# A change to a kernel

A Trainium2 kernel in raw Bass. Each change is traced through the code before it is run; then its result is given, and at the end why.

## The inputs

From the reference program:

~~~python
kernel_name = 'mk_metaformer_d1_conv_nhwc768_r4_41262d'
~~~

The reference program's inputs, by name, type and shape:

~~~text
x: float32 [4, 32, 32, 192]
L0_conv_Wq: float32 [192, 192]
L0_conv_bq: float32 [192]
L0_conv_Wk: float32 [192, 192]
L0_conv_bk: float32 [192]
L0_conv_Wv: float32 [192, 192]
L0_conv_bv: float32 [192]
L0_conv_Wp: float32 [192, 192]
L0_conv_bp: float32 [192]
L0_conv_rel_h: float32 [63, 16]
L0_conv_rel_w: float32 [63, 16]
L0_ffn_w1: float32 [768, 192]
L0_ffn_b1: float32 [768]
L0_ffn_alpha_w1: float32 [768]
L0_ffn_alpha_a1: float32 [192]
L0_ffn_w2: float32 [192, 768]
L0_ffn_b2: float32 [192]
L0_ffn_alpha_w2: float32 [192]
L0_ffn_alpha_a2: float32 [768]
~~~

## The kernel

This version passes the check below. Parts that the changes do not touch are left out, as marked.

~~~python
from contextlib import ExitStack
import concourse.bass as bass
from concourse import mybir
F32 = mybir.dt.float32
F16 = mybir.dt.float16
BF16 = mybir.dt.bfloat16
ALU = mybir.AluOpType
ACT = mybir.ActivationFunctionType
AX_X = mybir.AxisListType.X
P = 128
BATCH, GRID, C = 4, 32, 192
SEQ = GRID * GRID
TOKENS = BATCH * SEQ
NH = 12
HD = C // NH
QUAD = 4
NQUAD = NH // QUAD
# ... lines 18 to 20 left out
HALF = C // 2
GROUP = 512
TILES = GROUP // P
GROUPS = TOKENS // GROUP
HID = 768
# ... lines 26 to 31 stand in the diff
def need(eng, sem, value):
    if not isinstance(value, int) or value > 0:
        eng.wait_ge(sem, value)
class Group:
    def __init__(self, it, s):
        self.it, self.s, self.n = it, s, it * 2 + s
        self.first = isinstance(it, int) and self.n == 0
        self.last = isinstance(it, int) and self.n == GROUPS - 1
    def after(self, k):
        return Group(self.it + (self.s + k) // 2, (self.s + k) % 2)
# ... lines 42 to 50 left out
class Phase:
    def __init__(self, nc, name):
        self.nc, self.name, self.stack = nc, name, ExitStack()
# ... lines 54 to 58 left out
    def sb(self, name, shape, dt):
        return self.stack.enter_context(self.nc.sbuf_tensor(f"{self.name}_{name}", shape, dt))
    def ps(self, name, shape, dt):
        return self.stack.enter_context(self.nc.psum_tensor(f"{self.name}_{name}", shape, dt))
    def sem(self, name):
        return self.stack.enter_context(self.nc.semaphore(f"{self.name}_{name}"))
# ... lines 65 to 72 left out
class Keep:
    def __init__(self, nc, stack, name):
        self.nc, self.stack, self.name = nc, stack, name
    sb, sem = Phase.sb, Phase.sem
class Operands(Keep):
# ... lines 78 to 84 left out
    def __init__(self, nc, stack, kept, qk_dram, v_dram, bias_dram):
        super().__init__(nc, stack, "op")
        self.qk_dram, self.v_dram, self.bias_dram = qk_dram, v_dram, bias_dram
        self.mix_q = [kept] + [self.sb(f"mix_q{i}", [P, self.VARIANTS, QUAD, SEQ], F16) for i in (1, 2)]
        self.mix_k = [self.sb(f"mix_k{i}", [P, QUAD, SEQ], F16) for i in range(3)]
        self.v_u = [self.sb(f"v_u{i}", [P, KT, QUAD, SLOT], F32) for i in range(3)]
        self.ident = self.sb("ident", [P, P], F32)
        self.sum_pick = self.sb("sum_pick", [P, QUAD], F32)
        self.consts, self.const_step, self.hot_out = self.sem("consts"), self.sem("const_step"), self.sem("hot_out")
        self.loaded = [self.sem(f"loaded{i}") for i in range(3)]
        early, late = (m[:, :, :, :].rearrange("p v j t -> p (v j t)") for m in self.mix_q[1:])
        tokens = BATCH * SEQ
        self.q_parts = [early[:, i * tokens:(i + 1) * tokens].rearrange("p (b t) -> p b t", b=BATCH) for i in range(NQUAD)]
        self.row_table = early[:, NQUAD * tokens:NQUAD * tokens + 2 * GRID * P]
# ... lines 99 to 104 stand in the diff
        make_identity(pool, self.ident, const_step, consts)
        pool.memset(sum_pick[:, :], 0.0).then_inc(const_step, 1)
        pool.memset(hot_a[:, :], 0.0).then_inc(const_step, 1)
# ... lines 108 to 120 left out
        for tile, at, n, pattern in marks:
# ... lines 122 to 125 left out
        for i in range(3):
            for part in range(2):
                for at, hot, n in ((self.A_AT + part * BLK, hot_a, BLK), (self.B_AT + part * (BLK - 1), hot_b, BLK - 1)):
                    pool.dma_start(self.mix_k[i][at:at + n, :, :], hot[0:n, :].unsqueeze(1).to_broadcast([n, QUAD, SEQ])).then_inc(self.hot_out, 16)
            pool.dma_start(self.mix_k[i][self.MAX_ROW:P, :, :], ones[:, :].unsqueeze(1).to_broadcast([2, QUAD, SEQ])).then_inc(self.hot_out, 16)
        pool.wait_ge(self.hot_out, 16 * 15)
        pool.nop().then_inc(consts, 1)
    def load_qkv(self, sp, image, i):
        def q_or_k(which, part):
            chunk, half = ((which, i), (2, which))[i == 2]
            src = self.qk_dram[bass.ds(image, 1), chunk, part, half * QC:(half + 1) * QC, :]
            return src.rearrange("b (d j) t -> (b d) (j t)", d=HD)
        for r, part in enumerate((0, 0, 1, 1)):
            src = q_or_k(0, part).unsqueeze(1).to_broadcast([HD, self.VARIANTS, QUAD * SEQ])
            sp.dma_start(self.mix_q[i][r * HD:(r + 1) * HD, :, :, :].rearrange("p v j t -> p v (j t)"), src).then_inc(self.loaded[i], 16)
        for r, part in enumerate((0, 1, 0, 1)):
            sp.dma_start(self.mix_k[i][r * HD:(r + 1) * HD, :, :].rearrange("p j t -> p (j t)"), q_or_k(1, part)).then_inc(self.loaded[i], 16)
        sp.dma_start(self.v_u[i][:, :, :, :].rearrange("p k h e -> p k (h e)"),
                     self.v_dram[bass.ds(image, 1), :, :, i * QUAD * SLOT:(i + 1) * QUAD * SLOT].rearrange("b p k e -> (b p) k e")).then_inc(self.loaded[i], 16)
    def load_bias(self, sp, u, i):
# ... lines 146 to 148 left out
        for part in range(2):
            for at, n, fill in ((self.A_AT + part * BLK, BLK, a_parts), (self.B_AT + part * (BLK - 1), BLK - 1, b_parts)):
                for variant, t, first in fill:
                    src = self.bias_dram[bass.ds(u, 1), part, t, first * QUAD:(first + n) * QUAD, :]
                    src = src.rearrange("u (r j) q -> (u r) (j q)", j=QUAD)
                    if fill is a_parts and variant == 3:
                        sp.dma_start(self.mix_q[i][at:at + n, 3:5, :, :].rearrange("p v j t -> p v (j t)"),
                                     src.unsqueeze(1).to_broadcast([n, 2, QUAD * SEQ])).then_inc(self.loaded[i], 16)
                        continue
                    sp.dma_start(self.mix_q[i][at:at + n, variant, :, :].rearrange("p j t -> p (j t)"), src).then_inc(self.loaded[i], 16)
class FfnInputs(Keep):
    N_PARAMS = 3 + NH
    def __init__(self, nc, stack, area, x, wp, bp, b1, b2, att_dram):
        super().__init__(nc, stack, "fi")
        self.wp, self.bp, self.b1, self.b2, self.att_dram = wp, bp, b1, b2, att_dram
        self.x_v = x.rearrange("(n t p) c -> n p t c", t=TILES, p=P)
        self.wp_sb = self.sb("wp_sb", [P, NQUAD, C], F32)
        area, x_len, att_len = area[:, :, :, :].bitcast(F32).rearrange("p v j t -> p (v j t)"), TILES * C, NQUAD * GROUP
        self.x_in = [area[:, s * x_len:(s + 1) * x_len].rearrange("p (t c) -> p t c", c=C) for s in range(2)]
        self.att = [area[:, 2 * x_len + s * att_len:2 * x_len + (s + 1) * att_len].rearrange("p (g t) -> p g t", t=GROUP) for s in range(2)]
        rest = area[:, 2 * (x_len + att_len):]
        self.bp_row, self.b2_row, self.b1_sb = rest[:, 0:C], rest[:, C:2 * C], rest[:, 2 * C:2 * C + HT]
        self.params_in, self.wp_zeroed = self.sem("params_in"), self.sem("wp_zeroed")
        self.x_loaded = [self.sem(f"x_loaded{s}") for s in range(2)]
        self.att_loaded = [self.sem(f"att_loaded{s}") for s in range(2)]
    def clear(self, pool):
        pool.memset(self.wp_sb[:, :, :], 0.0).then_inc(self.wp_zeroed, 1)
    def load_biases(self, sp):
        for dst, src in ((self.bp_row, self.bp.partition_broadcast(P)), (self.b2_row, self.b2.partition_broadcast(P)), (self.b1_sb, self.b1)):
            sp.dma_start(dst[:, :], src).then_inc(self.params_in, 16)
    def load_wp(self, sp):
        sp.wait_ge(self.wp_zeroed, 1)
        for quad in range(NQUAD):
            for head in range(QUAD):
                r = (quad * QUAD + head) * HD
                sp.dma_start(self.wp_sb[head * SLOT:head * SLOT + HD, quad, :], self.wp[r:r + HD, :]).then_inc(self.params_in, 16)
# ... lines 185 to 193 stand in the diff
        self.own2 = self.sb("own2", [P, P // QUAD, QUAD], F32)
        self.own = self.sb("own", [P, QUAD], F32)
        self.mask_step, self.rel_in, self.own_made = (self.sem(n) for n in ("mask_step", "rel_in", "own_made"))
    def make_mask(self, pool):
        own2, mask_step = self.own2, self.mask_step
        pool.memset(own2[:, :, :], 0.0).then_inc(mask_step, 1)
        pool.wait_ge(mask_step, 1)
        pool.affine_select(out=own2[:, :, :], in_=own2[:, :, :], compare_op=ALU.not_equal, fill=1.0, base=0,
                           pattern=[[-QUAD, P // QUAD], [-1, QUAD]], channel_multiplier=1).then_inc(mask_step, 1)
    def load(self, sp):
        for t, src in enumerate((self.rel_h, self.rel_w)):
            for part in range(2):
                sp.dma_start(self.rel_rows[t][part * QC:(part + 1) * QC, :], src.unsqueeze(1).to_broadcast([HD, QUAD, REL])).then_inc(self.rel_in, 16)
    def make(self, dve):
        own, own2 = self.own, self.own2
        dve.wait_ge(self.mask_step, 2)
        dve.tensor_reduce(own[:, :], own2[:, :, :].rearrange("p a j -> p j a"), AX_X, ALU.add).then_inc(self.own_made, 1)
        dve.wait_ge(self.rel_in, 16 * 4)
# ... lines 212 to 219 stand in the diff
        w_v = ph.sb("w_v", [HALF, 2, C], F32)
        b_qk = ph.sb("b_qk", [P, 3], F32)
        s_qk = ph.sb("s_qk", [P, 3], F32)
# ... lines 223 to 237 stand in the diff
        qk_ps = [ph.ps(f"qk_ps{c}", [P, GROUP], F32) for c in range(3)]
        v_ps = ph.ps("v_ps", [P, TILES, 256], F32)
        weights_in = ph.sem("weights_in")
        zeroed, ident_made, consts_made, pool_consts = (ph.sem(n) for n in ("zeroed", "ident_made", "consts_made", "pool_consts"))
        x_loaded = [ph.sem(f"x_loaded{s}") for s in range(2)]
        stored = [ph.sem(f"stored{s}") for s in range(2)]
        stats_done, aggr_done, eps_done, pow_done = (ph.sem(n) for n in ("stats_done", "aggr_done", "eps_done", "pow_done"))
        newton, xn_done, xt_ready, t_done = (ph.sem(n) for n in ("newton", "xn_done", "xt_ready", "t_done"))
        qk_done, v_done, f32_done, hi_done, lo_done, v_out = (
            ph.sem(n) for n in ("qk_done", "v_done", "f32_done", "hi_done", "lo_done", "v_out"))
# ... lines 248 to 251 left out
        def _(sp):
            def load(g):
                sp.dma_start(x_in[g.s][:, :, :], x_v[bass.ds(g.n, 1), :, :, :].rearrange("n p t c -> (n p) t c")).then_inc(x_loaded[g.s], 16)
# ... lines 255 to 258 left out
            for w, b, at in ((wq, bq, 0), (wk, bk, QC)):
                sp.dma_start(w_qk[:, :, 2, at:at + QC], w[:, P:C].rearrange("(h p) c -> p h c", h=2)).then_inc(weights_in, 16)
                sp.dma_start(b_qk[at:at + QC, 2:3], b[P:C].rearrange("(p o) -> p o", o=1)).then_inc(weights_in, 16)
            for b, q0 in ((bq, 0), (bk, 1)):
                sp.dma_start(b_qk[:, q0:q0 + 1], b[0:P].rearrange("(p o) -> p o", o=1)).then_inc(weights_in, 16)
# ... lines 264 to 269 stand in the diff
                    load(g.after(2))
                image = g.it
                for c in range(3):
# ... lines 273 to 276 left out
                    for half, quad in (((0, 0), (1, 1)), (), ((0, 2),))[c]:
                        for part in range(2):
                            sp.dma_start(ops.q_parts[quad][part * QC:(part + 1) * QC, bass.ds(image, 1), g.s * GROUP:(g.s + 1) * GROUP],
                                         parts[g.s][half * QC:(half + 1) * QC, c, part:part + 1, :]).then_inc(stored[g.s], 16)
# ... lines 281 to 287 left out
        def _(pool):
# ... lines 289 to 298 left out
            tables.make_mask(pool)
            def emit(g):
                if not g.last:
                    inverse_std(g.after(1))
                for c in range(3):
# ... lines 304 to 309 stand in the diff
            def normalise(g):
                x_g, st, mv, rs = x_in[g.s], stats[g.s], meanvar[g.s], rstd[g.s]
# ... lines 312 to 322 left out
                dve.tensor_tensor(r1, r0, r0, ALU.mult).then_inc(newton, 1)
                dve.wait_ge(newton, g.n * 3 + 1)
                dve.scalar_tensor_tensor(out=r2, in0=r1, scalar=-0.5, in1=var_eps[g.s][:, :], op0=ALU.mult, op1=ALU.mult).then_inc(newton, 1)
                dve.wait_ge(newton, g.n * 3 + 2)
                dve.scalar_tensor_tensor(out=r1, in0=r2, scalar=1.5, in1=r0, op0=ALU.add, op1=ALU.mult).then_inc(newton, 1)
# ... lines 328 to 334 left out
            dve.memset(s_qk[:, 1:2], HD ** -0.5).then_inc(consts_made, 1)
            dve.memset(s_qk[QC:P, 2:3], HD ** -0.5).then_inc(consts_made, 1)
# ... lines 337 to 342 stand in the diff
                if not g.last:
                    normalise(g.after(1))
                need(dve, lo_done, (g.n - 1) * 3)
                for c in range(3):
                    dve.wait_ge(qk_done, g.n * 3 + c + 1)
                    dve.tensor_scalar(full[g.s][:, c, :], qk_ps[c][:, :], b_qk[:, c:c + 1], s_qk[:, c:c + 1], ALU.add, ALU.mult).then_inc(f32_done, 1)
                dve.wait_ge(v_done, g.n + 1)
                need(dve, stored[g.s], g.it * (16 * per_group))
                for t in range(TILES):
# ... lines 352 to 359 stand in the diff
                act.wait_ge(t_done, g.n + 1)
                need(act, v_done, g.n - 1)
                act.activation(x_t[g.s][:, :, :], t_ps[0:HALF, :, :], ACT.Copy).then_inc(xt_ready, 1)
            take_turned(FIRST)
            def emit(g):
                need(act, stored[g.s], g.it * (16 * per_group))
                for c in range(3):
                    act.wait_ge(f32_done, g.n * 3 + c + 1)
# ... lines 368 to 373 stand in the diff
            def turn(g):
                pe.wait_ge(xn_done, g.n + 1)
                need(pe, xt_ready, g.n)
# ... lines 377 to 380 left out
            pe.wait_ge(ident_made, 1)
            turn(FIRST)
            pe.wait_ge(weights_in, 16 * n_weights)
            def emit(g):
# ... lines 385 to 392 left out
                need(pe, v_out, g.n)
                for t in range(TILES):
                    for h in range(2):
                        last = pe.matmul(v_ps[:, t, 0:C], x_t[g.s][:, h, t * P:(t + 1) * P], w_v[:, h, :], start=(h == 0), stop=(h == 1))
# ... lines 397 to 448 stand in the diff
            sp.wait_ge(stored[0], 32 * NQUAD)
        @block.tensor
        def _(pe):
            for i, (quad, t) in enumerate(work):
# ... lines 453 to 466 stand in the diff
            prep.turn(pe, 1)
        def spots(i, t, ch):
            half, first = divmod(ch * PER, BLK)
            for other in range(2):
                places = []
                for part in range(2):
                    st = stage[i % 2][:, part, :, :].rearrange("p b (R C r c) -> p b R C r c", R=2, C=2, r=BLK)
                    if t == 0:
                        places.append(st[:, :, half, other, first:first + PER, :].rearrange("p b r c -> p r b c"))
                    else:
                        places.append(st[:, :, other, half, :, first:first + PER].rearrange("p b r c -> p c b r"))
                yield b_ps[(i * chunks + ch) % RING][:, :, :, other * BLK:(other + 1) * BLK], places[0], places[1]
# ... lines 479 to 488 stand in the diff
                    act.wait_ge(mm_done, k + 1)
                    for value, hi, lo in spots(i, t, ch):
                        last = act.activation(hi, value, ACT.Copy)
                    last.then_inc(hi_done, 1)
# ... lines 493 to 503 stand in the diff
                    for value, hi, lo in spots(i, t, ch):
                        last = dve.tensor_tensor(lo, value, hi, ALU.subtract)
                    last.then_inc(lo_done, 1)
                if i == 0:
                    prep.scales(dve)
# ... lines 509 to 511 left out
def phase_attention(nc, ops, ffn_in, max_dram, out_dram):
    STEPS = 2 * KT
    LAG = 2
    PRING = 4
    PIECES = QUAD * KT * 2
    PER_STEP = PIECES // STEPS
    LEAD = 3
    RING = 3
    with Phase(nc, "at") as ph:
        mix_q, mix_k, v_u, ident, sum_pick = ops.mix_q, ops.mix_k, ops.v_u, ops.ident, ops.sum_pick
# ... lines 522 to 537 left out
        scores_done, exp_done, pv_done = (ph.sem(n) for n in ("scores_done", "exp_done", "pv_done"))
        piece_done, reduced = ph.sem("piece_done"), ph.sem("reduced")
        max_done, max_turned, neg_hi, neg_done = (ph.sem(n) for n in ("max_done", "max_turned", "neg_hi", "neg_done"))
        o_out, sums_done, inv_done, wide_done, spread_done, norm_done = (
            ph.sem(n) for n in ("o_out", "sums_done", "inv_done", "wide_done", "spread_done", "norm_done"))
        o_stored = [ph.sem(f"o_stored{i}") for i in range(2)]
        block = ph.block()
        class Unit:
            def __init__(self, u, image, static):
                self.u, self.image, self.buf = u, image, static % 3
                self.quad = static % NQUAD
                self.turn = image
                self.first, self.last = isinstance(u, int) and u == 0, isinstance(u, int) and u == UNITS - 1
            def after(self, k):
                static = self.buf + k
                return Unit(self.u + k, self.image + static // 3, static)
# ... lines 554 to 561 left out
        def pieces(n):
            at = PIECES // 2 + (LEAD + n) * PER_STEP
            return list(range(at, at + PER_STEP))
        TURN_AT = {1: STEPS // 2 - LEAD, 0: STEPS - LEAD}
# ... lines 566 to 572 stand in the diff
            def take(*use):
                bank_of[use] = free.pop(0)
# ... lines 575 to 588 stand in the diff
                    if n == SUMS_AT[k]:
                        take("half", 1 - k)
                    if n == SPREAD_AT[k]:
                        free.append(bank_of["half", 1 - k])
# ... lines 593 to 610 left out
        def _(sp):
            def load(unit):
                ops.load_qkv(sp, unit.image, unit.buf)
                ops.load_bias(sp, unit.u, unit.buf)
            def load_max(unit, half):
                sp.wait_ge(neg_done, unit.u * 2 + half + 1)
                sp.dma_start(max_dram[half].rearrange("h r p -> r h p"), neg_max[half][:, :, :]).then_inc(neg_out[half], 16)
                sp.wait_ge(neg_out[half], (unit.u + 1) * 16)
                for variant in range(ops.VARIANTS):
                    sp.dma_start(mix_q[unit.buf][MAX_ROW:P, variant, :, half * GROUP:(half + 1) * GROUP],
                                 max_dram[half].rearrange("h (j t) p -> h j (t p)", j=QUAD)
                                 ).then_inc((max_spread if variant else max_loaded)[half], 16)
            def store(unit, half):
                sp.wait_ge(norm_done, unit.u * 2 + half + 1)
                dst = out_dram[bass.ds(unit.image * 2 + half, 1), :, unit.quad, :].rearrange("n p t -> (n p) t")
                sp.dma_start(dst, o_n[half][:, :]).then_inc(o_stored[half], 16)
            ops.load_qkv(sp, 0, 1)
            sp.wait_ge(ops.last_stored, 32 * NQUAD)
            ops.load_bias(sp, 1, 1)
# ... lines 630 to 641 stand in the diff
            each_unit(sp, emit)
            sp.wait_ge(o_stored[0], 16 * UNITS)
            sp.wait_ge(o_stored[1], 16 * (UNITS - 1))
            ffn_in.load_biases(sp)
            ffn_in.load(sp, FIRST)
# ... lines 647 to 651 left out
        def _(pe):
# ... lines 653 to 668 left out
            def scores(unit, n, j):
                half, kt = n // KT, TILE_ORDER[n % KT]
                pair = j // 2
                step = unit.u * STEPS + n
# ... lines 673 to 679 left out
            def weigh(unit, n):
                half, at = divmod(n, KT)
                kt = TILE_ORDER[at]
                step = unit.u * STEPS + n
                pe.wait_ge(exp_done, step * 2 + 2)
# ... lines 685 to 704 left out
            pe.wait_ge(consts, 3)
            pe.wait_ge(loaded[0], 16 * N_LOADS)
# ... lines 707 to 713 stand in the diff
                for n in range(STEPS):
                    if n % KT == 0:
                        pe.wait_ge(max_loaded[n // KT], (unit.u + 1) * 16)
                    if n % KT == 2:
                        pe.wait_ge(max_spread[n // KT], (unit.u + 1) * (16 * (ops.VARIANTS - 1)))
                    todo = [at for at in pieces(n) if at < PIECES or not unit.last]
                    if PIECES in todo:
                        pe.wait_ge(loaded[nxt.buf], (nxt.turn + 1) * (16 * N_LOADS))
                    for j in range(QUAD):
                        for at in todo[BEFORE[j]:BEFORE[j + 1]]:
# ... lines 724 to 730 stand in the diff
                    if n >= LAG:
                        weigh(unit, n - LAG)
                    elif not unit.first:
                        weigh(unit.after(-1), STEPS + n - LAG)
                    for at in todo[AFTER:]:
# ... lines 736 to 748 left out
        def _(act):
            def exps(unit, n):
                step = unit.u * STEPS + n
                need(act, pv_done, step - PRING + 1)
                for pair in range(2):
                    act.wait_ge(scores_done, step * 2 + pair + 1)
# ... lines 755 to 769 left out
        def _(dve):
# ... lines 771 to 774 left out
            def join_max(unit, half):
                owner = unit if half == 1 else unit.after(1)
                dve.wait_ge(reduced, owner.u * PIECES + (half + 1) * (PIECES // 2))
# ... lines 778 to 780 left out
            def negate(unit, half):
# ... lines 782 to 785 left out
                turned = r_bank("maxima", half)[0:QUAD * TILES, 0:P]
                dve.tensor_scalar(neg_max[half][:, 0, :], turned, -1.0, None, ALU.mult).then_inc(neg_hi, 1)
                dve.wait_ge(neg_hi, count)
                dve.scalar_tensor_tensor(out=neg_max[half][:, 1, :], in0=turned, scalar=-1.0, in1=neg_max[half][:, 0, :],
                                         op0=ALU.mult, op1=ALU.subtract).then_inc(neg_done, 1)
            def invert(unit, half):
# ... lines 792 to 795 left out
                dve.tensor_copy(inv_wide[half][:, :, :], inv[:, :].unsqueeze(2).to_broadcast([P, TILES * QUAD, SLOT])).then_inc(wide_done, 1)
            def normalise(unit, half):
                dve.wait_ge(spread_done, unit.u * 2 + half + 1)
                dve.tensor_tensor(o_n[half][:, :], o_sb[half][:, :], r_bank("half", half)[:, :], ALU.mult).then_inc(norm_done, 1)
            def step_pieces(unit, n):
                turned = [half for half, step in TURN_AT.items() if n == step and (half == 1 or not unit.last)]
                for half in turned:
                    join_max(unit, half)
# ... lines 804 to 810 stand in the diff
                if at == PIECES + PIECES // 2:
# ... lines 812 to 818 stand in the diff
                    step_pieces(unit, n)
                    for half, owner in ((1, None if unit.first else unit.after(-1)), (0, unit)):
# ... lines 821 to 823 left out
                            normalise(owner, half)
            each_unit(dve, emit)
# ... lines 826 to 857 stand in the diff
    def load(self, sp):
        w1, aw1, aa1, w2, aw2, aw2_cols, aa2 = self.dram
        for dst, src in ((self.w1_f[:, :, :], w1.rearrange("(t p) c -> p t c", p=P)), (self.w2_f[:, :, :], w2.rearrange("(h p) c -> p h c", h=2)),
                         (self.aw1_sb[:, :], aw1), (self.aw2_sb[:, :], aw2_cols), (self.s2_row[:, :], aw2.partition_broadcast(P)),
                         (self.aa1_row[:, :], aa1.partition_broadcast(P)), (self.aa2_row[:, :], aa2.partition_broadcast(P))):
            sp.dma_start(dst, src).then_inc(self.params_in, 16)
    def chain(self, dve, ins):
        ins.then_inc(self.chained, 1)
        self.links += 1
        dve.wait_ge(self.chained, self.links)
    def scales(self, dve):
        step, link = self.step, lambda ins: self.chain(dve, ins)
        dve.wait_ge(self.params_in, 16 * 7)
        dve.reciprocal(self.inv_w1[:, :], self.aw1_sb[:, :]).then_inc(self.scaled, 1)
        dve.reciprocal(self.inv_w2[:, :], self.aw2_sb[:, :]).then_inc(self.scaled, 1)
# ... lines 873 to 879 left out
        for at, edge, limit, op in ((0, 10.0, QP, ALU.min), (1, -10.0, QN, ALU.max)):
            link(dve.tensor_scalar(self.bound[:, at:at + 1], self.inv_a2, edge, MAGIC, ALU.mult, ALU.add))
            link(dve.tensor_scalar(self.bound[:, 2 + at:3 + at], self.bound[:, at:at + 1], MAGIC + limit, None, op))
    def quantise(self, pool):
        pool.wait_ge(self.scaled, 2)
        w1 = [(self.w1_f[:, i, :], self.w1_q[:, i, :], self.inv_w1[:, i:i + 1]) for i in range(HT)]
        w2 = [(self.w2_f[:, i, :], self.w2_q[:, i, :], self.inv_w2[:, i:i + 1]) for i in range(2)]
# ... lines 887 to 921 left out
def phase_ffn(nc, ffn_in, wt, out):
    with Phase(nc, "ff") as ph:
        wp_sb, bp_row, b2_row, b1_sb, x_in, att = ffn_in.wp_sb, ffn_in.bp_row, ffn_in.b2_row, ffn_in.b1_sb, ffn_in.x_in, ffn_in.att
        params_in, x_loaded, att_loaded, N_PARAMS = ffn_in.params_in, ffn_in.x_loaded, ffn_in.att_loaded, ffn_in.N_PARAMS
# ... lines 926 to 948 left out
        zeroed, ident_made, pool_consts, magic_made = (ph.sem(n) for n in ("zeroed", "ident_made", "pool_consts", "magic_made"))
# ... lines 950 to 956 left out
        f_done, scaled, res_done = (ph.sem(n) for n in ("f_done", "scaled", "res_done"))
# ... lines 958 to 961 left out
        def _(sp):
            def store(g):
                sp.wait_ge(res_done, g.n + 1)
                sp.dma_start(out_v[bass.ds(g.n, 1), :, :, :].rearrange("n p t c -> (n p) t c"), res[g.s][:, :, :]).then_inc(stored[g.s], 16)
# ... lines 966 to 1020 left out
        def _(dve):
# ... lines 1022 to 1056 left out
            def stage_b(g, hf):
                part = slice(hf * half_h, (hf + 1) * half_h)
# ... lines 1059 to 1086 left out
        def _(act):
            act.wait_ge(magic_made, 1)
            act.wait_ge(params_in, 16 * N_PARAMS)
            def emit(g):
# ... lines 1091 to 1098 left out
                for hf in range(2):
                    part = slice(hf * half_h, (hf + 1) * half_h)
# ... lines 1101 to 1104 left out
        def _(pe):
# ... lines 1106 to 1133 left out
            pe.wait_ge(ident_made, 1)
            pe.wait_ge(params_in, 16 * N_PARAMS)
# ... lines 1136 to 1145 left out
def build(nc, a, out):
    qk_dram = nc.dram_tensor("qk_parts", (BATCH, 3, 2, P, SEQ), F16).ap()
    v_dram = nc.dram_tensor("v_rows", (BATCH, P, KT, NH * SLOT), F32).ap()
    bias_dram = nc.dram_tensor("bias_parts", (UNITS, 2, 2, P, SEQ), F16).ap()
# ... lines 1150 to 1163 stand in the diff
def kernel(**inputs):
    import numpy as _np
    import concourse.bacc as _bacc
# ... lines 1167 to 1192 left out
~~~

## The check

Each version is built for the chip and then run in the instruction-level simulator with its race detector on. The run must end, and the outputs must be finite and agree with the reference within bounds. A version can fail by a data race, a semaphore race, a deadlock, NaN or inf, wrong values, a read of memory that it has not written, or a refusal by the build. The simulator fills memory that was never written with NaN and refuses most reads of bytes that still belong to an earlier tile. The race detector takes semaphore waits and drains, with what follows from them, as order. Queue order serves between TensorE's matmuls and transposes, except in the row-tile case below; on another engine it does not order a compute instruction's write after an earlier compute instruction's read, whatever the distance. It also counts as data races, when nothing orders them, two engines on one PSUM bank and 32-partition quadrant, reads included; two matmuls from different row tiles of one tiling mode into one bank and quadrant; and two Pool instructions in which different Q7 cores both read or both write the same 16 partitions, the cores being counted from each operand's start partition. A wait on an engine's compute instruction covers its earlier compute instructions. Most reads of SBUF or PSUM bytes last written under another tensor's name are refused, padding included.

## Change 1, to the kernel above

~~~diff
--- before.py
+++ after.py
@@ -26,6 +26,8 @@
 HT = HID // P
 KT = SEQ // P
 SLOT = 32
+PER = 8
+CHUNKS = GRID // PER
 BLK = GRID // 2
 MAGIC = 1.5 * 2.0 ** 23
 QN, QP = -8.0, 7.0
@@ -99,6 +101,9 @@
         self.stage = [late[:, i * 2 * tokens:(i + 1) * 2 * tokens].rearrange("p (h b t) -> p h b t", h=2, b=BATCH) for i in range(2)]
         self.parts_area = late[:, 0:12 * GROUP]
         self.spare = late[:, 4 * tokens:].bitcast(F32)
+        first = self.mix_q[0][:, :, :, :].bitcast(F32).rearrange("p v j t -> p (v j t)")
+        self.full_area, first = first[:, 0:6 * GROUP], first[:, 6 * GROUP:]
+        self.diff_area, self.weight_area = first[:, 0:CHUNKS * PER * P], first[:, CHUNKS * PER * P:]
         self.last_stored = self.sem("last_stored")
     def make_consts(self, pool, hot_a, hot_b, ones):
         consts, const_step, sum_pick = self.consts, self.const_step, self.sum_pick
@@ -185,9 +190,15 @@
     def load(self, sp, g):
         sp.dma_start(self.att[g.s][:, :, :], self.att_dram[bass.ds(g.n, 1), :, :, :].rearrange("n p g t -> (n p) g t")).then_inc(self.att_loaded[g.s], 16)
         sp.dma_start(self.x_in[g.s][:, :, :], self.x_v[bass.ds(g.n, 1), :, :, :].rearrange("n p t c -> (n p) t c")).then_inc(self.x_loaded[g.s], 16)
+def first_row(c):
+    return GRID - (c % CHUNKS + 1) * PER
 class RelTables(Keep):
-    def __init__(self, nc, stack, rel_h, rel_w):
+    def __init__(self, nc, stack, ops, rel_h, rel_w):
         super().__init__(nc, stack, "rt")
+        tables = [ops.row_table, self.sb("col_table", [P, 2 * GRID * P], F16)]
+        self.tab = [x[:, :].rearrange("p (h a m) -> p h a m", h=2, a=GRID) for x in tables]
+        self.diff = [ops.diff_area[:, c * PER * P:(c + 1) * PER * P].rearrange("p (n m) -> p n m", m=P) for c in range(CHUNKS)]
+        self.rel_made, self.diff_done, self.tab_hi, self.tab_lo = (self.sem(n) for n in ("rel_made", "diff_done", "tab_hi", "tab_lo"))
         self.rel_h, self.rel_w = rel_h, rel_w
         self.rel = [self.sb(f"rel{t}", [P, REL, QUAD], F32) for t in range(2)]
         self.rel_rows = [self.sb(f"rel_rows{t}", [P, REL], F32) for t in range(2)]
@@ -212,8 +223,27 @@
         dve.wait_ge(self.own_made, 1)
         for t in range(2):
             for head in range(QUAD):
-                dve.tensor_scalar(self.rel[t][:, :, head], self.rel_rows[t][:, :], own[:, head:head + 1], None, ALU.mult)
-def phase_project(nc, x, wq, bq, wk, bk, wv, bv, tables, ops, qk_dram, v_dram):
+                last = dve.tensor_scalar(self.rel[t][:, :, head], self.rel_rows[t][:, :], own[:, head:head + 1], None, ALU.mult)
+        last.then_inc(self.rel_made, 1)
+    def table_part(self, c, part):
+        return self.tab[c // CHUNKS][:, part, first_row(c):first_row(c) + PER, :]
+    def make_diff(self, pool, c):
+        if c == 0:
+            pool.wait_ge(self.rel_made, 1)
+        need(pool, self.tab_lo, c - CHUNKS + 1)
+        rel = self.rel[c // CHUNKS]
+        for n in range(PER):
+            a = first_row(c) + n
+            last = pool.tensor_tensor(out=self.diff[c % CHUNKS][:, n, :].rearrange("p (r h) -> p r h", h=QUAD), in0=rel[:, a:a + GRID, :],
+                                      in1=rel[:, a + GRID - 1:a + GRID, :].to_broadcast([P, GRID, QUAD]), op=ALU.subtract)
+        last.then_inc(self.diff_done, 1)
+    def make_high(self, act, c):
+        act.wait_ge(self.diff_done, c + 1)
+        act.activation(self.table_part(c, 0), self.diff[c % CHUNKS][:, :, :], ACT.Copy).then_inc(self.tab_hi, 1)
+    def make_low(self, dve, c):
+        dve.wait_ge(self.tab_hi, c + 1)
+        dve.tensor_tensor(self.table_part(c, 1), self.diff[c % CHUNKS][:, :, :], self.table_part(c, 0), ALU.subtract).then_inc(self.tab_lo, 1)
+def phase_project(nc, x, wq, bq, wk, bk, wv, bv, tables, ops, prepare, qk_dram, v_dram):
     with Phase(nc, "pr") as ph:
         ident = ph.sb("ident", [P, P], F32)
         w_qk = ph.sb("w_qk", [HALF, 2, 3, P], F32)
@@ -223,15 +253,14 @@
         b_v = ph.sb("b_v", [P, C], F32)
         half_neg = ph.sb("half_neg", [P, TILES], F32)
         eps = ph.sb("eps", [P, TILES], F32)
-        x_in = [ph.sb(f"x_in{s}", [P, TILES, C], F32) for s in range(2)]
-        x_n = [ph.sb(f"x_n{s}", [P, TILES, C], F32) for s in range(2)]
-        x_t = [ph.sb(f"x_t{s}", [HALF, 2, GROUP], F32) for s in range(2)]
+        areas = [m[:, :, :].bitcast(F32).rearrange("p j t -> p (j t)") for m in ops.mix_k]
+        x_in, x_n = ([area[:, s * TILES * C:(s + 1) * TILES * C].rearrange("p (t c) -> p t c", c=C) for s in range(2)] for area in (areas[0], areas[2]))
+        x_t = [areas[1][0:HALF, s * 2 * GROUP:(s + 1) * 2 * GROUP].rearrange("p (h t) -> p h t", h=2) for s in range(2)]
         stats = [ph.sb(f"stats{s}", [P, TILES, 6], F32) for s in range(2)]
         meanvar = [ph.sb(f"meanvar{s}", [P, TILES, 2], F32) for s in range(2)]
         var_eps = [ph.sb(f"var_eps{s}", [P, TILES], F32) for s in range(2)]
         rstd = [ph.sb(f"rstd{s}", [P, 3, TILES], F32) for s in range(2)]
-        early = ops.mix_q[0][:, :, :, :].bitcast(F32).rearrange("p v j t -> p (v j t)")
-        full = [early[:, s * 3 * GROUP:(s + 1) * 3 * GROUP].rearrange("p (c t) -> p c t", c=3) for s in range(2)]
+        full = [ops.full_area[:, s * 3 * GROUP:(s + 1) * 3 * GROUP].rearrange("p (c t) -> p c t", c=3) for s in range(2)]
         parts = [ops.parts_area[:, s * 6 * GROUP:(s + 1) * 6 * GROUP].rearrange("p (c h t) -> p c h t", c=3, h=2) for s in range(2)]
         v_st = [ph.sb(f"v_st{s}", [P, TILES, NH, SLOT], F32) for s in range(2)]
         t_ps = ph.ps("t_ps", [P, 2, GROUP], F32)
@@ -264,6 +293,7 @@
             sp.dma_start(w_v[:, :, :], wv.rearrange("(h p) c -> p h c", h=2)).then_inc(weights_in, 16)
             sp.dma_start(b_v[:, :], bv.partition_broadcast(P)).then_inc(weights_in, 16)
             tables.load(sp)
+            prepare.load(sp)
             def emit(g):
                 if not (g.last or g.after(1).last):
                     sp.wait_ge(xn_done, g.n + 1)
@@ -304,6 +334,8 @@
                     pool.wait_ge(hi_done, g.n * 3 + c + 1)
                     pool.tensor_tensor(out=parts[g.s][:, c, 1, :], in0=full[g.s][:, c, :], in1=parts[g.s][:, c, 0, :],
                                        op=ALU.subtract).then_inc(lo_done, 1)
+                    if isinstance(g.n, int) and 1 <= g.n * 3 + c <= CHUNKS:
+                        tables.make_diff(pool, g.n * 3 + c - 1)
             each_group(pool, emit)
         @block.vector
         def _(dve):
@@ -337,6 +369,7 @@
             for s in range(2):
                 dve.memset(v_st[s][:, :, :, :], 1.0).then_inc(consts_made, 1)
             normalise(FIRST)
+            tables.make(dve)
             dve.wait_ge(weights_in, 16 * n_weights)
             dve.wait_ge(consts_made, 5)
             def emit(g):
@@ -352,8 +385,10 @@
                     last = dve.tensor_tensor(v_st[g.s][:, t, :, 0:HD], v_ps[:, t, 0:C].rearrange("p (h d) -> p h d", d=HD),
                                              b_v[:, :].rearrange("p (h d) -> p h d", d=HD), ALU.add)
                 last.then_inc(v_out, 1)
+                if g.after(1).last:
+                    for c in range(CHUNKS):
+                        tables.make_low(dve, c)
             each_group(dve, emit)
-            tables.make(dve)
         @block.scalar
         def _(act):
             def take_turned(g):
@@ -368,6 +403,9 @@
                     act.activation(parts[g.s][:, c, 0, :], full[g.s][:, c, :], ACT.Copy).then_inc(hi_done, 1)
                     if c == 0 and not g.last:
                         take_turned(g.after(1))
+                if g.after(1).last:
+                    for c in range(CHUNKS):
+                        tables.make_high(act, c)
             each_group(act, emit)
         @block.tensor
         def _(pe):
@@ -397,52 +435,38 @@
                 last.then_inc(v_done, 1)
             each_group(pe, emit)
 def phase_rel_bias(nc, tables, bias_dram, ops, prepare):
-    PER = 8
     RING = 3
     TURN_AFTER = 4
     with Phase(nc, "rb") as ph:
         q_parts = ops.q_parts
-        tab = [ops.row_table, ph.sb("col_table", [P, 2 * GRID * P], F16)]
-        tab = [x[:, :].rearrange("p (h a m) -> p h a m", h=2, a=GRID) for x in tab]
-        diff = [ph.sb(f"diff{i}", [P, PER, GRID, QUAD], F32) for i in range(2)]
         hot_a, hot_b, ones = ph.sb("hot_a", [BLK, SEQ], F16), ph.sb("hot_b", [BLK, SEQ], F16), ph.sb("ones", [2, SEQ], F16)
         stage = ops.stage
         b_ps = [ph.ps(f"b_ps{i}", [P, PER, BATCH, GRID], F32) for i in range(RING)]
         mm_done, hi_done, lo_done = (ph.sem(n) for n in ("mm_done", "hi_done", "lo_done"))
-        diff_done, tab_hi, tab_lo = (ph.sem(n) for n in ("diff_done", "tab_hi", "tab_lo"))
         stored = [ph.sem("stored0"), ops.last_stored]
-        prep = prepare(ph, ops)
+        prep = prepare(ph)
         block = ph.block()
         work = [(quad, t) for quad in range(NQUAD) for t in range(2)]
-        chunks = GRID // PER
-        def first_row(c):
-            return GRID - (c % chunks + 1) * PER
-        def table_part(c, part):
-            return tab[c // chunks][:, part, first_row(c):first_row(c) + PER, :]
+        chunks = CHUNKS
         @block.gpsimd
         def _(pool):
-            for c in range(2 * chunks):
-                need(pool, tab_lo, c - 1)
-                rel = tables.rel[c // chunks]
-                for n in range(PER):
-                    a = first_row(c) + n
-                    last = pool.tensor_tensor(out=diff[c % 2][:, n, :, :], in0=rel[:, a:a + GRID, :],
-                                              in1=rel[:, a + GRID - 1:a + GRID, :].to_broadcast([P, GRID, QUAD]), op=ALU.subtract)
-                last.then_inc(diff_done, 1)
+            for c in range(CHUNKS, 2 * CHUNKS):
+                tables.make_diff(pool, c)
             ops.make_consts(pool, hot_a, hot_b, ones)
             prep.pool(pool)
             prep.quantise(pool)
         @block.sync
         def _(sp):
-            prep.load(sp)
             for i, (quad, t) in enumerate(work):
                 sp.wait_ge(hi_done, (i + 1) * chunks)
                 sp.wait_ge(lo_done, (i + 1) * chunks)
                 for part in range(2):
                     dst = bias_dram.rearrange("(b g) h t r q -> g h t r b q", g=NQUAD)[quad, part, t]
                     sp.dma_start(dst, stage[i % 2][:, part, :, :]).then_inc(stored[i % 2], 16)
+                if i == 2:
+                    sp.wait_ge(prep.quantised, 2)
+                    ops.load_qkv(sp, 0, 0)
                 if i == 3:
-                    ops.load_qkv(sp, 0, 0)
                     sp.wait_ge(stored[1], 64)
                     sp.wait_ge(stored[0], 64)
                     ops.load_bias(sp, 0, 0)
@@ -453,14 +477,14 @@
                 q = q_parts[quad][:, :, :].rearrange("p b (R C r c) -> p b R C r c", R=2, C=2, r=BLK)
                 for ch in range(chunks):
                     k = i * chunks + ch
-                    if i < 2:
-                        pe.wait_ge(tab_lo, k + 1)
+                    if i == 1:
+                        pe.wait_ge(tables.tab_lo, k + 1)
                     need(pe, lo_done, k - RING + 1)
                     for j in range(PER):
                         at = ch * PER + j
                         rhs = q[:, :, at // BLK, :, at % BLK, :] if t == 0 else q[:, :, :, at // BLK, :, at % BLK]
                         for part in range(2):
-                            last = pe.matmul(b_ps[k % RING][:, j, :, :], tab[t][:, part, GRID - 1 - at, :], rhs, start=(part == 0), stop=(part == 1))
+                            last = pe.matmul(b_ps[k % RING][:, j, :, :], tables.tab[t][:, part, GRID - 1 - at, :], rhs, start=(part == 0), stop=(part == 1))
                     last.then_inc(mm_done, 1)
                 if i == TURN_AFTER:
                     prep.turn(pe, 0)
@@ -479,10 +503,9 @@
         @block.scalar
         def _(act):
             for i, (quad, t) in enumerate(work):
-                if i < 2:
-                    for c in range(i * chunks, (i + 1) * chunks):
-                        act.wait_ge(diff_done, c + 1)
-                        act.activation(table_part(c, 0), diff[c % 2][:, :, :, :].rearrange("p a r h -> p a (r h)"), ACT.Copy).then_inc(tab_hi, 1)
+                if i == 1:
+                    for c in range(CHUNKS, 2 * CHUNKS):
+                        tables.make_high(act, c)
                 need(act, stored[i % 2], 32 * (i // 2))
                 for ch in range(chunks):
                     k = i * chunks + ch
@@ -493,11 +516,9 @@
         @block.vector
         def _(dve):
             for i, (quad, t) in enumerate(work):
-                if i < 2:
-                    for c in range(i * chunks, (i + 1) * chunks):
-                        dve.wait_ge(tab_hi, c + 1)
-                        dve.tensor_tensor(table_part(c, 1), diff[c % 2][:, :, :, :].rearrange("p a r h -> p a (r h)"), table_part(c, 0),
-                                          ALU.subtract).then_inc(tab_lo, 1)
+                if i == 1:
+                    for c in range(CHUNKS, 2 * CHUNKS):
+                        tables.make_low(dve, c)
                 for ch in range(chunks):
                     k = i * chunks + ch
                     dve.wait_ge(hi_done, k + 1)
@@ -566,7 +587,8 @@
         O_AT = (LAG - 1, KT + LAG - 1)
         SUMS_AT = (O_AT[0] + 1, O_AT[1] + 1)
         SPREAD_AT = (SUMS_AT[0] + 1, SUMS_AT[1] + 1)
-        BEFORE, AFTER = (0, 1, 1, 2, 2), 4
+        TURN_J = 1
+        BEFORE, AFTER = (0, 1, 1, 2, 2), 3
         bank_of, before_of, had = {}, {}, {}
         def assign(lag):
             free = list(range(RING))
@@ -575,14 +597,14 @@
                 before_of[use] = had.get(bank_of[use])
                 had[bank_of[use]] = (use, lag)
             for n in range(STEPS):
-                for at in pieces(n)[:BEFORE[2]]:
+                for at in pieces(n)[:BEFORE[TURN_J + 1]]:
                     take("piece", at)
                     free.append(bank_of["piece", at])
                 for half, step in TURN_AT.items():
                     if n == step:
                         take("maxima", half)
                         free.append(bank_of["maxima", half])
-                for at in pieces(n)[BEFORE[2]:]:
+                for at in pieces(n)[BEFORE[TURN_J + 1]:]:
                     take("piece", at)
                     free.append(bank_of["piece", at])
                 for k in range(2):
@@ -630,12 +652,12 @@
             ffn_in.load_wp(sp)
             load_max(Unit(0, 0, 0), 0)
             def emit(unit):
+                if not unit.first:
+                    store(unit.after(-1), 1)
+                load_max(unit, 1)
                 if not (isinstance(unit.u, int) and unit.u + 2 >= UNITS):
                     need(sp, pv_done, unit.u * STEPS)
                     load(unit.after(2))
-                if not unit.first:
-                    store(unit.after(-1), 1)
-                load_max(unit, 1)
                 store(unit, 0)
                 if not unit.last:
                     load_max(unit.after(1), 0)
@@ -707,7 +729,7 @@
             for at in [at for n in range(STEPS) for at in pieces(n)]:
                 if at >= PIECES:
                     piece(BEFORE_FIRST, at)
-                if at == PIECES + PIECES // 2 + BEFORE[2] - 1:
+                if at == PIECES + PIECES // 2 + BEFORE[TURN_J + 1] - 1:
                     turn(BEFORE_FIRST, 0)
             def emit(unit):
                 nxt = unit.after(1)
@@ -724,7 +746,7 @@
                             piece(unit, at)
                         scores(unit, n, j)
                         for half, step in TURN_AT.items():
-                            if (n, j) == (step, 1) and (half == 1 or not unit.last):
+                            if (n, j) == (step, TURN_J) and (half == 1 or not unit.last):
                                 turn(unit, half)
                     for at in todo[BEFORE[QUAD]:AFTER]:
                         piece(unit, at)
@@ -804,7 +826,7 @@
                 for k, at in enumerate(pieces(n)):
                     if at < PIECES or not unit.last:
                         reduce_piece(unit, at)
-                    if k == BEFORE[2]:
+                    if k == BEFORE[TURN_J + 1]:
                         for half in turned:
                             negate(unit, half)
             for at in [at for n in range(STEPS) for at in pieces(n)]:
@@ -812,7 +834,7 @@
                     join_max(BEFORE_FIRST, 0)
                 if at >= PIECES:
                     reduce_piece(BEFORE_FIRST, at)
-                if at == PIECES + PIECES // 2 + BEFORE[2]:
+                if at == PIECES + PIECES // 2 + BEFORE[TURN_J + 1]:
                     negate(BEFORE_FIRST, 0)
             def emit(unit):
                 for n in range(STEPS):
@@ -826,32 +848,37 @@
             last = Unit(UNITS - 1, BATCH - 1, UNITS - 1)
             invert(last, 1)
             normalise(last, 1)
-class Weights:
-    def __init__(self, stack, nc, w1, aw1, aa1, w2, aw2, aw2_cols, aa2):
-        def sb(name, shape, dt):
-            return stack.enter_context(nc.sbuf_tensor(f"wt_{name}", shape, dt))
+class Weights(Keep):
+    def __init__(self, nc, stack, w1, aw1, aa1, w2, aw2, aw2_cols, aa2):
+        super().__init__(nc, stack, "wt")
         self.dram = (w1, aw1, aa1, w2, aw2, aw2_cols, aa2)
-        self.w1_t = sb("w1_t", [HALF, 2, HID], BF16)
-        self.w2_t = sb("w2_t", [P, HT, C], BF16)
-        self.s1 = sb("s1", [P, HT], F32)
-        self.s2_row = sb("s2_row", [P, C], F32)
-        self.step = sb("step", [P, 6], F32)
-        self.bound = sb("bound", [P, 4], F32)
+        self.w1_t = self.sb("w1_t", [HALF, 2, HID], BF16)
+        self.w2_t = self.sb("w2_t", [P, HT, C], BF16)
+        self.s1 = self.sb("s1", [P, HT], F32)
+        self.s2_row = self.sb("s2_row", [P, C], F32)
+        self.step = self.sb("step", [P, 6], F32)
+        self.bound = self.sb("bound", [P, 4], F32)
         self.inv_a1, self.inv_a2 = self.step[:, 4:5], self.step[:, 5:6]
-    def __call__(self, ph, ops):
-        self.aw1_sb, self.inv_w1 = ph.sb("aw1_sb", [P, HT], F32), ph.sb("inv_w1", [P, HT], F32)
-        self.aw2_sb, self.inv_w2 = ph.sb("aw2_sb", [HALF, 2], F32), ph.sb("inv_w2", [HALF, 2], F32)
-        self.aa1_row, self.aa2_row = ops.spare[:, 2 * HID:2 * HID + C], ph.sb("aa2_row", [P, HID], F32)
-        self.w1_f, self.w2_f = ph.sb("w1_f", [P, HT, C], F32), ops.spare[0:HALF, 0:2 * HID].rearrange("p (h c) -> p h c", h=2)
+        self.zeroed, self.ident_made, self.params_in, self.chained, self.turned, self.copied, self.scaled, self.stepped, self.quantised = (
+            self.sem(n) for n in ("zeroed", "ident_made", "params_in", "chained", "turned", "copied", "scaled", "stepped", "quantised"))
+        self.links = 0
+    def place(self, ops):
+        area, lens = ops.weight_area, (HT * C, HID, C, HT, HT, 2, 2)
+        assert sum(lens) <= area.shape[1]
+        places = []
+        for n in lens:
+            places.append(area[:, 0:n])
+            area = area[:, n:]
+        self.w1_f = places[0].rearrange("p (t c) -> p t c", c=C)
+        self.aa2_row, self.aa1_row, self.aw1_sb, self.inv_w1 = places[1:5]
+        self.aw2_sb, self.inv_w2 = (x[0:HALF, :] for x in places[5:])
+        self.w2_f = ops.spare[0:HALF, 0:2 * HID].rearrange("p (h c) -> p h c", h=2)
         wide1, wide2 = (v[:, :, :, :].bitcast(BF16).rearrange("p k h e -> p (k h e)") for v in ops.v_u[1:])
         self.w1_q = wide1[:, 0:HT * C].rearrange("p (t c) -> p t c", c=C)
         self.w2_q = wide2[0:HALF, 0:2 * HID].rearrange("p (h c) -> p h c", h=2)
+    def __call__(self, ph):
         self.ident = ph.sb("ident", [P, P], BF16)
         self.w_ps = ph.ps("w_ps", [P, 2, 2 * GROUP], BF16)
-        self.zeroed, self.ident_made, self.params_in, self.chained, self.turned, self.copied = (
-            ph.sem(n) for n in ("zeroed", "ident_made", "params_in", "chained", "turned", "copied"))
-        self.scaled, self.stepped, self.quantised = ph.sem("scaled"), ph.sem("stepped"), ph.sem("quantised")
-        self.links = 0
         return self
     def pool(self, pool):
         make_identity(pool, self.ident, self.zeroed, self.ident_made)
@@ -1150,14 +1177,15 @@
     max_dram = nc.dram_tensor("max_rows", (2, 2, QUAD * TILES, P), F16).ap()
     att_dram = nc.dram_tensor("att", (GROUPS, P, NQUAD, GROUP), F32).ap()
     with ExitStack() as kept:
-        weights = Weights(kept, nc, a["w1"], a["alpha_w1"], a["alpha_a1"], a["w2"], a["alpha_w2"], a["alpha_w2_cols"], a["alpha_a2"])
+        weights = Weights(nc, kept, a["w1"], a["alpha_w1"], a["alpha_a1"], a["w2"], a["alpha_w2"], a["alpha_w2_cols"], a["alpha_a2"])
         mix_q0 = kept.enter_context(nc.sbuf_tensor("op_mix_q0", [P, Operands.VARIANTS, QUAD, SEQ], F16))
         ffn_in = FfnInputs(nc, kept, mix_q0, a["x"], a["Wp"], a["bp"], a["b1"], a["b2"], att_dram)
         with ExitStack() as attending:
             ops = Operands(nc, attending, mix_q0, qk_dram, v_dram, bias_dram)
+            weights.place(ops)
             with ExitStack() as relating:
-                tables = RelTables(nc, relating, a["rel_h"], a["rel_w"])
-                phase_project(nc, a["x"], a["Wq"], a["bq"], a["Wk"], a["bk"], a["Wv"], a["bv"], tables, ops, qk_dram, v_dram)
+                tables = RelTables(nc, relating, ops, a["rel_h"], a["rel_w"])
+                phase_project(nc, a["x"], a["Wq"], a["bq"], a["Wk"], a["bk"], a["Wv"], a["bv"], tables, ops, weights, qk_dram, v_dram)
                 phase_rel_bias(nc, tables, bias_dram, ops, weights)
             phase_attention(nc, ops, ffn_in, max_dram, att_dram)
         phase_ffn(nc, ffn_in, weights, out)
~~~

### Trace

1. Hunks in order.
 - `PER`, `CHUNKS` become module constants (8, 4).
 - `Operands` splits mix_q[0], seen as F32, into `full_area`, `diff_area`, `weight_area`.
 - `RelTables` gains `col_table`, four diff slots, four semaphores, and `make_diff/high/low`.
 - `phase_project` puts x_in, x_n, x_t into mix_k[0], [2], [1], loads the weights, runs `tables.make` early, and builds chunks 0..3 of the row table.
 - `phase_rel_bias` builds only chunks 4..7; `prep.load` leaves; `load_qkv(sp, 0, 0)` moves from i == 3 to i == 2 behind `quantised`.
 - Attention: `TURN_J = 1`, `AFTER` 4 to 3, SP loads unit u+2 after `load_max(unit, 1)`.
 - `Weights` takes kept semaphores and `place`.

2. Do the parts of mix_q[0] overlap? The writes to variants `3:5` give five variants, so 5*4*1024 F16 = 10240 F32 a partition. full takes 3072, diff 4*8*128 = 4096, leaving 3072. `lens` is 6*192 + 768 + 192 + 6 + 6 + 2 + 2 = 2128, under 3072, so the assert holds and the parts are disjoint. `full` needs 2*3*512 = 3072, exactly.

3. The mix_k views: 4*1024 F16 = 2048 F32. x_in and x_n need 2*4*192 = 1536; x_t needs 2*2*512 = 2048. All fit, each in its own tensor. Later users in rel_bias (constants by DMA, `load_qkv`) write the bytes under the same tensor's name.

4. Space in project: x_in, x_n and x_t free 6 + 6 + 8 = 20 KiB; `col_table` adds 2*32*128*2 = 16 KiB. The phase shrinks. rel_bias loses its diff buffers, w1_f and aa2_row as well.

5. `row_table` is early columns 12288 to 20480; q_parts use 0 to 12288. The DMA stores into q_parts therefore never meet the ACT and DVE table writes now done in project. The weight load into `spare` is late from column 16384, while `parts_area` ends at 6144 and stage at 16384. No overlap.

6. Can `tables.make` stall DVE? It waits `mask_step` 2, from `tables.make_mask(pool)` before Pool's groups, and `rel_in` 64, from `tables.load(sp)` before SP's groups. Neither printed source depends on DVE's emit. `own_made` is DVE's own increment, made before its wait. `rel_made` rises on the last of eight tensor_scalars, and a wait on it covers the earlier ones.

7. Pool's chunks: the condition `1 <= g.n * 3 + c <= CHUNKS` gives (0,1), (0,2), (1,0), (1,1), so chunks 0, 1, 2, 3. Group 0 and 1 must be static; `each_group` is left out, but `need` skipping integers at or below zero, with values like `(g.n - 1) * 3`, matches a static first trip. Chunk 0 waits `rel_made` 1, raised before DVE's emit. `need(pool, tab_lo, c - 3)` asks -3..0: no wait, and the four slots are fresh.
 Rows: a runs up to 24 + 7 = 31, so the slice ends at 63, as in the removed code. All operands start at partition 0, F32 in SBUF, so each Q7 core keeps its own partitions.

8. ACT and DVE at `g.after(1).last`, that is g.n = 6: `make_high(c)` waits `diff_done` 1..4, raised in Pool's groups 0 and 1; `make_low(c)` waits `tab_hi` 1..4. ACT does not wait on `tab_lo`. No cycle. DVE sees the diff writes through tab_hi, which follows diff_done.

9. rel_bias, chunks 4..7: Pool needs `tab_lo` 1..4, already reached in project, so reuse of slots 0..3 follows their last reader, make_low. ACT at i = 1 waits `diff_done` 5..8, DVE `tab_hi` 5..8, PE `tab_lo` k + 1 = 5..8. The counts agree with semaphores that live across both phases in `relating`.
 PE dropped its wait for i = 0. Does anything order the row table before it? The row table is finished inside the project block; PE's reads come in a new block. The block's end is in left-out lines; q_parts and qk_dram cross the same boundary.

10. Weights: seven DMAs raise `params_in` to 112; no project wait counts it (`weights_in` is another semaphore). `scales` waits 16 * 7 in rel_bias, so loads still in flight at the phase change are covered. The semaphore is held in `kept`, so it is not released between.

11. The moved `load_qkv(sp, 0, 0)` overwrites rows 0..63 of all of mix_q[0], diff and weights included. Who still reads them?
 - Diff: SP at i = 2 has waited `hi_done` and `lo_done` 12; make_high and make_low are earlier on ACT and DVE (i = 1), so they are covered, and Pool's writes come before them.
 - Weights on DVE: `prep.scales(dve)` runs at the end of i = 0, before those lo increments.
 - Weights on Pool: `sp.wait_ge(prep.quantised, 2)`. The increments are left out; the name and two operands w1 and w2 suit two.
 - `load_bias(sp, 0, 0)`, which writes the upper rows, stays at i == 3, later still.
 v_u[0] is free: w1_q and w2_q lie in v_u[1] and v_u[2].

12. Does that SP wait deadlock? Pool needs tab_lo up to 4, then its constant DMAs, then `scaled` 2 from DVE after i = 0. DVE at i = 0 needs only hi_done. SP's stores of i = 0, 1 and 2 precede the wait. Nothing printed on Pool's path needs SP beyond that point.

13. Attention: `BEFORE[TURN_J + 1]` is BEFORE[2] = 1, the old value, so turn and negate do not move. AFTER = 3 sends the fourth piece past `weigh`. Does `assign` still match? The turn still follows piece 0, pieces 1..3 keep their order, and `assign` takes "half" after all pieces. The PE lines after `todo[AFTER:]` are left out. `weigh` at n needs exps of n - 2, which do not depend on piece 3 of n.

14. SP order: PE at unit u, n = 5 (at = 32 + 8*4 = 64) waits for unit u+1, loaded in emit(u-1). That load now follows `load_max(u-1, 1)`, whose neg_done comes at n = 5 of u-1. `store(u-1, 1)` at the head of emit(u) waits norm_done, reached some steps into u, while max_loaded[1] is wanted only at n = 8. No ring. `need(sp, pv_done, unit.u * STEPS)` still precedes the overwriting load; being later only makes it safer. Unit 2's load follows the `last_stored` wait in the prologue.

15. Nothing followed to a failure. The riskiest new access is the early `load_qkv` over diff and weight areas, closed by `sp.wait_ge(prep.quantised, 2)` together with the lo_done wait for 12. What remains open is the unseen quantise counts and `each_group`. The forecast is a pass.

Verdict before the run: it passes the check (chance of passing: 82 in 100).

### Result

The version passed the check.

## Why change 1 passed

A near version deadlocked:

~~~text
DeadlockException: Deadlock detected!
simulate(): machine quiescent with 47 timeline(s) still parked — deadlock:
  core 0 I-1261: parked on SemWait { wait: SyncWait { sync_type: semaphore, id: 121, ant_name: Some("op_last_stored"), wait_mode: sem_ge_imm, wait_value: Some(64), wait_reg: None }, receive_overhead_ns: 0 }
  core 0 I-1702: parked on SemWait { wait: SyncWait { sync_type: semaphore, id: 154, ant_name: Some("rb_lo_done"), wait_mode: sem_ge_imm, wait_value: Some(21), wait_reg: None }, receive_overhead_ns: 29 }
~~~

From that version to this one:

~~~diff
--- before.py
+++ after.py
@@ -467,4 +467,5 @@
                     sp.wait_ge(prep.quantised, 2)
                     ops.load_qkv(sp, 0, 0)
+                if i == 3:
                     sp.wait_ge(stored[1], 64)
                     sp.wait_ge(stored[0], 64)
~~~

The easiest place to break is the SP loop of `phase_rel_bias`, where the change moves `ops.load_qkv(sp, 0, 0)` to `if i == 2:`. Each trip issues two stores, so it adds 32 to `stored[i % 2]`. After the stores of i = 2, `stored[0]` can reach 64 (i = 0 and 2), but `stored[1]`, which is `ops.last_stored`, can reach only 32 (i = 1). Its second 32 comes from the stores that SP issues at i = 3.

The line `if i == 3:` keeps `sp.wait_ge(stored[1], 64)` behind those stores, so both counts are reachable. By the code, the rule is that an engine cannot wait for increments of DMAs that it issues itself only later.

The near version lacks that line, so the wait ran at i = 2. Its message shows `op_last_stored` parked at 64, likely SP. The other printed wait follows: ACT at i = 5 needs `stored[1]` at 32 * 2 = 64, so `hi_done` and `lo_done` stop at 20. PE at k = 23 then waits `lo_done` 23 - 3 + 1 = 21, the printed value, likely the second instruction.

The early load itself is kept safe by `sp.wait_ge(prep.quantised, 2)` and the `hi_done` and `lo_done` waits for 12.

On a chip. No chip run of this version is shown, and a pass in the simulator leaves that open.

The trace in hindsight. The forecast was right. Steps 11 and 12 decided it: they close the early load over the diff and weight areas and find no cycle behind `quantised`. Step 11 says `load_bias` "stays at i == 3", but the two `stored` waits for 64 before it were never counted, and the near version broke there.

Step 12 is false in "DVE at i = 0 needs only hi_done": `prep.scales(dve)` at the end of i = 0 also waits `params_in` 16 * 7 = 112. `prepare.load(sp)` issues those seven DMAs in the project phase, so the conclusion stands.

Steps 7, 9, 13 and 15 leaned on left-out lines: `each_group`, the block's end, PE's trailing pieces and the quantise counts. The pass settles these for the simulator only.

To carry over. When a load is moved to an earlier trip of a loop that issues its own stores, count for each wait beside it what the stores issued up to that trip can raise, per alternating semaphore.
